# A change to a kernel

A Trainium2 kernel in Tile for eight cores. Each change is traced through the code before it is run; then its result is given, and at the end why.

## The inputs

From the reference program:

~~~python
kernel_name = 'mk_prb_d1_jaxref_r4_b65854'
~~~

The reference program's inputs, by name, type and shape, before any split over the cores:

~~~text
L0_attn_x: bfloat16 [2, 2048, 512]
L0_attn_in_proj_w: bfloat16 [2048, 512]
L0_attn_conv_w: bfloat16 [1024, 4]
L0_attn_conv_b: bfloat16 [1024]
L0_attn_x_proj_w: bfloat16 [1296, 1024]
L0_attn_dt_proj_w: bfloat16 [16, 16]
L0_attn_dt_proj_b: bfloat16 [16]
L0_attn_A_log: bfloat16 [16]
L0_attn_D: bfloat16 [16]
L0_attn_out_proj_w: bfloat16 [512, 1024]
L0_ffn_w1: bfloat16 [1408, 512]
L0_ffn_w2: bfloat16 [1408, 512]
L0_ffn_w3: bfloat16 [512, 1408]
~~~

## The kernel

This version passes the check below. Lines that stand in the diff are not repeated here, as marked.

~~~python
import numpy as np
import ml_dtypes
from concourse import mybir
import concourse.bass as bass
BF = mybir.dt.bfloat16
F32 = mybir.dt.float32
AF = mybir.ActivationFunctionType
OP = mybir.AluOpType
PS = bass.MemoryType.PSUM
AX = mybir.AxisListType
# ... lines 11 to 16 stand in the diff
        "L0_attn_out_proj_w": eight,
    }
def _consts():
    bf = ml_dtypes.bfloat16
# ... lines 21 to 28 stand in the diff
    lsel = np.zeros((8, 512), np.float32)
    for e in range(2):
        for c in range(4):
            lsel[e * 4 + c, c * 128:(c + 1) * 128] = 1.0
    pc = np.zeros((8, 8), np.float32)
    for rank in range(8):
        q = rank % 4
        pc[rank, 0] = 1.0 if q > 0 else 0.0
        for j in range(3):
# ... lines 38 to 129 stand in the diff
                V.bn_stats(out=st[:, t, :], in_=xt[:, t, :])
# ... lines 131 to 138 stand in the diff
                V.tensor_scalar(xn[:, t, :], xt[:, t, :], mv[:, t, 0:1], rstd[:, t:t + 1], OP.subtract, OP.mult)
            xT = P.tile([128, 4, 512], BF, name="xT")
            xTh = P.tile([128, 4, 4], BF, name="xTh")
            for hf in range(2):
                pt = SM.tile([128, 4, 256], BF, name="pt", tag="s")
                for t in range(2):
# ... lines 145 to 151 stand in the diff
            V.tensor_copy(xTh[:], pt[:])
            gs = P.tile([128, 4], F32, name="gs")
            V.memset(gs[:], 0.0)
            junk = P.tile([88, 1408], BF, name="junk", tag="t_xd2")
            for i in range(2):
                A.activation(junk[:, 0:1024].rearrange("p (a b) -> p a b", a=2), nat12[:, 2 * i:2 * i + 2, :], AF.Abs,
                             accum_out=gs[0:88, i:i + 1])
            A.activation(junk[0:64, :], nat3[:], AF.Abs, accum_out=gs[0:64, 2:3])
            bcast(e_gam[:], gs[:])
            mwx = P.tile([128, 8, 128], BF, name="mwx", tag="t_f1")
            mwbc = P.tile([128, 32, 8], BF, name="mwbc")
            pt = SM.tile([128, 8, 32], BF, name="pt", tag="s")
            for kt in range(8):
                T.transpose(pt[:, kt, :], natbc[:, kt * 128:(kt + 1) * 128], ident[0:32, 0:32])
            A.copy(mwbc[:].rearrange("p i k -> p k i"), pt[:])
            bcast(e_wbc[:], mwbc[:].rearrange("p a b -> p (a b)"))
            pt = SM.tile([128, 8, 128], BF, name="pt", tag="s")
            for kt in range(8):
# ... lines 170 to 296 stand in the diff
            T.matmul(pcs[:, 1, :], lhsT=ones[:], rhs=af, start=True, stop=True)
            pct = SM.tile([16, 512], F32, name="pct", tag="s")
            for c in range(4):
# ... lines 300 to 323 stand in the diff
                for g in range(2):
                    gs_ = slice(g * 512, (g + 1) * 512)
                    pm = MM.tile([128, 512], F32, name="pm", tag="m")
                    for kt in range(8):
                        T.matmul(pm[:], lhsT=xbr[:, kt, t * 128:(t + 1) * 128], rhs=wxv[:, 4 * g:4 * g + 4, kt, :],
# ... lines 329 to 377 stand in the diff
                    for kt in range(4):
                        T.matmul(p_[:], lhsT=w12v[:, :, kt, w_, j], rhs=xT[:, kt, :], start=kt == 0, stop=kt == 3)
# ... lines 380 to 401 stand in the diff
            ew = P.tile([128, 3, 16], F32, name="ew")
            V.tensor_scalar(ew[:, 0, :], Tj[1], pcb[:, 4:5], pcb[:, 1:2], OP.mult, OP.add)
            V.scalar_tensor_tensor(ew[:, 0, :], Tj[2], pcb[:, 5:6], ew[:, 0, :], OP.mult, OP.add)
            V.tensor_scalar(ew[:, 1, :], Tj[2], pcb[:, 5:6], pcb[:, 2:3], OP.mult, OP.add)
# ... lines 406 to 446 stand in the diff
~~~

## The check

Each version is built for the chip and then run in the instruction-level simulator with its race detector on. The run must end, and the outputs must be finite and agree with the reference within bounds. A version can fail by a data race, a semaphore race, a deadlock, NaN or inf, wrong values, a read of memory that it has not written, or a refusal by the build. The simulator fills memory that was never written with NaN and refuses most reads of bytes that still belong to an earlier tile. Tile gives a tile its slot at its first write; tiles of one tag take their slots in the order in which the code first writes them, while other ready work may be reordered; a deadlock over slots is found when the kernel is built.

## Change 1, to the kernel above

~~~diff
--- before.py
+++ after.py
@@ -11,6 +11,7 @@
 def input_shard_spec():
     eight = (("core_a", "core_b", "hbm"), None)
     return {
+        "L0_attn_in_proj_w": eight,
         "L0_ffn_w1": eight,
         "L0_ffn_w2": eight,
         "L0_ffn_w3": eight,
@@ -21,8 +22,6 @@
     k = np.arange(128)
     tri = (k[:, None] <= k[None, :]).astype(np.float32)
     cbf = np.concatenate([np.eye(128, dtype=np.float32), tri], axis=1).astype(bf)
-    m = np.arange(1024)
-    hpind = (np.arange(16)[:, None] == (m // 64)[None, :]).astype(bf)
     col = np.arange(2048) // 128
     r = np.arange(64)
     ind = np.where(((r % 32)[:, None] == col[None, :]) & (r % 32 < 16)[:, None], -1.0, 0.0).astype(bf)
@@ -38,92 +37,98 @@
             pc[rank, 1 + j] = 0.0 if j < q else -30000.0
         pc[rank, 4] = 1.0 if q > 1 else 0.0
         pc[rank, 5] = 1.0 if q > 2 else 0.0
-    return tri, cbf, hpind, ind, lsel.astype(bf), pc
+    return tri, cbf, ind, lsel.astype(bf), pc
 def kernel(tc, ins, outs):
     nc = tc.nc
     out = outs[0].rearrange("b s d -> (b s) d")
     x = ins["L0_attn_x"].rearrange("b s d -> (b s) d")
     win, wxp = ins["L0_attn_in_proj_w"], ins["L0_attn_x_proj_w"]
-    tri_d, cbf_d, hpind_d, ind_d, lsel_d, pc_d = (nc.inline_tensor(a, name=n) for a, n in zip(
-        _consts(), ("k_tri", "k_cbf", "k_hpind", "k_ind", "k_lsel", "k_pc")))
+    tri_d, cbf_d, ind_d, lsel_d, pc_d = (nc.inline_tensor(a, name=n) for a, n in zip(
+        _consts(), ("k_tri", "k_cbf", "k_ind", "k_lsel", "k_pc")))
     stg = nc.dram_tensor("stg", [8, 128, 1056], BF)
     cst_d = nc.dram_tensor("cst_d", [2, 16, 512], BF)
     V, A, G, T, S = nc.vector, nc.scalar, nc.gpsimd, nc.tensor, nc.sync
+    def heads(ap, n=8):
+        return ap.rearrange("p (h q) -> p h q", h=n)
+    def over(ap, n=8):
+        return ap.unsqueeze(2).to_broadcast([128, n, 64])
     with (
         tc.tile_pool(name="P", bufs=1) as P,
         tc.tile_pool(name="W", bufs=2) as W,
         tc.tile_pool(name="mm", bufs=5, space=PS) as MM,
         tc.tile_pool(name="sm", bufs=3, space=PS) as SM,
     ):
-        e_winx = P.tile([128, 8, 512], BF, name="e_winx", tag="t_winx")
-        e_winz = P.tile([128, 8, 512], BF, name="e_winz", tag="t_winz")
+        e_win = [P.tile([128, 8, 512], BF, name=f"e_win{i}", tag=f"t_win{i}") for i in range(2)]
         e_wx = P.tile([128, 8, 1024], BF, name="e_wx", tag="t_wx")
         e_wbc = P.tile([128, 8, 256], BF, name="e_wbc", tag="t_m3")
         e_w12 = P.tile([128, 8, 1408], BF, name="e_w12")
         e_w3o = P.tile([128, 8, 1216], BF, name="e_w3o")
         e_gam = P.tile([128, 8, 4], F32, name="e_gam")
         outg = nc.dram_tensor("outg", [4, 8, 128, 512], BF)
-        shared = [e_winx[:], e_winz[:], e_wx[:], e_wbc[:], e_w12[:], e_w3o[:], e_gam[:], stg[:], outg[:]]
-        with tc.collective(replica_groups=[list(range(8))], shared_outs=shared, sems=12) as cc:
+        shared = [e_win[0][:], e_win[1][:], e_wx[:], e_wbc[:], e_w12[:], e_w3o[:], e_gam[:], stg[:], outg[:]]
+        with (
+            tc.collective(replica_groups=[list(range(8))], shared_outs=shared, sems=12) as cc,
+            tc.manual_schedule(engines={mybir.EngineType.PE}),
+        ):
             sems = list(cc.sems)
             def bcast(dst, src, acq=None, pat="R p f -> S p R f"):
                 s = sems.pop(0)
                 inc = cc.remote_dma_broadcast_einops(dst, src, remote_sem=s, repeat=pat)
                 cc.wait_inc(s, inc, acquire=[dst if acq is None else acq])
+            A.preload_act_table_set("natural_log_exp_and_others")
             pid = S.partition_id()
-            xt = P.tile([128, 5, 512], BF, name="xt")
-            V.memset(xt[:, 4, :], 0.0)
-            natw = P.tile([128, 2, 512], BF, name="natw")
+            natw = P.tile([128, 2, 512], BF, name="natw", tag="t_xd0")
             cbf = P.tile([128, 256], BF, name="cbf")
             ident, trib = cbf[:, 0:128], cbf[:, 128:256]
             A.dma_start(out=cbf[:], in_=cbf_d[:, :])
-            S.dma_start(out=natw[:, 0, :], in_=win[bass.ds(pid * 128, 128), :])
-            S.dma_start(out=xt[:, 0:4, :], in_=x[bass.ds(pid * 512, 512), :].rearrange("(t p) d -> p t d", p=128))
+            A.dma_start(out=natw[:], in_=win.rearrange("(i p) d -> p i d", p=128))
+            nat12 = P.tile([88, 4, 512], BF, name="nat12", tag="t_m0")
+            nat3 = P.tile([64, 1408], BF, name="nat3")
+            nato = P.tile([64, 1024], BF, name="nato")
+            xt = P.tile([128, 5, 512], BF, name="xt")
+            V.memset(xt[:, 4, :], 0.0)
+            xr = x[bass.ds(pid * 512, 512), :].rearrange("(t p) d -> p t d", p=128)
+            S.dma_start(out=xt[:, 0:2, :], in_=xr[:, 0:2])
+            S.dma_start(out=xt[:, 2:4, :], in_=xr[:, 2:4])
             S.dma_start(out=xt[0:3, 4, :], in_=x[bass.ds((pid * 512 + 4093) % 4096, 3), :])
             pcb = P.tile([128, 8], F32, name="pcb")
             S.dma_start(out=pcb[:], in_=pc_d[bass.ds(pid, 1), :].to_broadcast([128, 8]))
-            S.dma_start(out=natw[:, 1, :], in_=win[bass.ds(pid * 128 + 1024, 128), :])
-            nat12 = P.tile([88, 4, 512], BF, name="nat12", tag="t_m0")
-            nat3 = P.tile([64, 1408], BF, name="nat3", tag="t_xd1")
-            nato = P.tile([64, 1024], BF, name="nato")
             A.dma_start(out=nat12[:, 0:2, :], in_=ins["L0_ffn_w1"].rearrange("(b p) d -> p b d", p=88))
             A.dma_start(out=nat12[:, 2:4, :], in_=ins["L0_ffn_w2"].rearrange("(b p) d -> p b d", p=88))
             A.dma_start(out=nat3[:], in_=ins["L0_ffn_w3"][:, :])
             natx = P.tile([128, 1024], BF, name="natx", tag="t_f0")
             natbc = P.tile([32, 1024], BF, name="natbc", tag="t_f2")
+            S.dma_start(out=natbc[:], in_=wxp[bass.ds(pid * 32 + 1040, 32), :])
             S.dma_start(out=natx[:], in_=wxp[bass.ds(pid * 128, 128), :])
-            S.dma_start(out=natbc[:], in_=wxp[bass.ds(pid * 32 + 1040, 32), :])
             wdt = P.tile([16, 1024], BF, name="wdt")
-            S.dma_start(out=wdt[:], in_=wxp[1024:1040, :])
             dtwT = P.tile([16, 16], BF, name="dtwT")
             cwb = P.tile([128, 8, 4], BF, name="cwb")
             cbb = P.tile([128, 8], BF, name="cbb")
             rows = P.tile([128, 48], BF, name="rows")
             with nc.allow_non_contiguous_dma(reason="small weights"):
-                S.dma_start(out=dtwT[:], in_=ins["L0_attn_dt_proj_w"].rearrange("h r -> r h"))
                 S.dma_start(out=cwb[:], in_=ins["L0_attn_conv_w"].rearrange("(m p) k -> p m k", p=128))
                 S.dma_start(out=cbb[:], in_=ins["L0_attn_conv_b"][:].rearrange("(m p) -> p m", p=128))
+                S.dma_start(out=wdt[:], in_=wxp[1024:1040, :])
+                S.dma_start(out=dtwT[:], in_=ins["L0_attn_dt_proj_w"].rearrange("h r -> r h"))
             for i, nm in enumerate(("L0_attn_dt_proj_b", "L0_attn_A_log", "L0_attn_D")):
-                A.dma_start(out=rows[:, i * 16:(i + 1) * 16], in_=ins[nm][:].partition_broadcast(128))
-            A.dma_start(out=nato[:], in_=ins["L0_attn_out_proj_w"][:, :])
+                S.dma_start(out=rows[:, i * 16:(i + 1) * 16], in_=ins[nm][:].partition_broadcast(128))
+            S.dma_start(out=nato[:], in_=ins["L0_attn_out_proj_w"][:, :])
             tri = P.tile([128, 128], F32, name="tri")
-            A.dma_start(out=tri[:], in_=tri_d[:, :])
+            S.dma_start(out=tri[:], in_=tri_d[:, :])
             ones = P.tile([128, 128], F32, name="ones")
-            G.memset(ones[:], 1.0)
-            hpind = P.tile([16, 1024], BF, name="hpind")
-            A.dma_start(out=hpind[:], in_=hpind_d[:, :])
+            V.memset(ones[:], 1.0)
             rx = P.tile([72, 2048], BF, name="rx")
-            A.dma_start(out=rx[0:64, :], in_=ind_d[:, :])
+            S.dma_start(out=rx[0:64, :], in_=ind_d[:, :])
             lx = P.tile([72, 512], BF, name="lx")
             V.memset(lx[:], 0.0)
-            A.dma_start(out=lx[64:72, :], in_=lsel_d[:, :])
-            for i, e_w in enumerate((e_winx, e_winz)):
+            S.dma_start(out=lx[64:72, :], in_=lsel_d[:, :])
+            for i in range(2):
                 pt = SM.tile([128, 512], BF, name="pt", tag="s")
                 for kt in range(4):
                     T.transpose(pt[:, kt * 128:(kt + 1) * 128], natw[:, i, kt * 128:(kt + 1) * 128], ident)
                 mw = P.tile([128, 512], BF, name=f"mw{i}")
-                A.copy(mw[:], pt[:])
-                bcast(e_w[:], mw[:])
+                V.tensor_copy(mw[:], pt[:])
+                bcast(e_win[i][:], mw[:])
             st = P.tile([128, 5, 6], F32, name="st")
             mv = P.tile([128, 5, 2], F32, name="mv")
             for t in range(5):
@@ -131,8 +136,8 @@
                 V.bn_aggr(out=mv[:, t, :], in_=st[:, t, :])
             rstd = P.tile([128, 5], F32, name="rstd")
             V.tensor_scalar(rstd[:], mv[:, :, 1], 1e-5, None, OP.add)
-            A.activation(rstd[:], rstd[:], AF.Sqrt)
-            V.reciprocal(rstd[:], rstd[:])
+            A.activation(rstd[:], rstd[:], AF.Ln)
+            A.activation(rstd[:], rstd[:], AF.Exp, scale=-0.5)
             V.tensor_scalar(rstd[:, 4:5], rstd[:, 4:5], pcb[:, 0:1], None, OP.mult)
             xn = P.tile([128, 5, 512], BF, name="xn", tag="t_m2")
             for t in range(5):
@@ -145,7 +150,7 @@
                     for kt in range(4):
                         T.transpose(pt[:, kt, t * 128:(t + 1) * 128],
                                     xn[:, hf * 2 + t, kt * 128:(kt + 1) * 128], ident)
-                V.tensor_copy(xT[:, :, hf * 256:(hf + 1) * 256], pt[:])
+                (A.copy if hf else V.tensor_copy)(xT[:, :, hf * 256:(hf + 1) * 256], pt[:])
             pt = SM.tile([128, 4, 4], BF, name="pt", tag="s")
             for kt in range(4):
                 T.transpose(pt[:, kt, :], xn[0:4, 4, kt * 128:(kt + 1) * 128], ident[0:4, 0:4])
@@ -170,127 +175,116 @@
                 T.transpose(pt[:, kt, :], natx[:, kt * 128:(kt + 1) * 128], ident)
             A.copy(mwx[:], pt[:])
             bcast(e_wx[:], mwx[:].rearrange("p a b -> p (a b)"))
-            dtW = P.tile([128, 8, 16], BF, name="dtW")
-            pw = SM.tile([128, 8, 16], F32, name="pw", tag="s")
-            for kt in range(8):
-                T.matmul(pw[:, kt, :], lhsT=wdt[:, kt * 128:(kt + 1) * 128], rhs=dtwT[:], start=True, stop=True)
-            V.tensor_copy(dtW[:], pw[:])
             cw = P.tile([128, 8, 4], F32, name="cw")
             cb = P.tile([128, 8], F32, name="cb")
             rowf = P.tile([128, 48], F32, name="rowf")
             V.tensor_copy(cw[:], cwb[:])
             V.tensor_copy(cb[:], cbb[:])
             V.tensor_copy(rowf[:], rows[:])
-            Drow = P.tile([128, 1024], BF, name="Drow")
-            G.tensor_copy(Drow[:].rearrange("p (h q) -> p h q", h=16),
-                          rowf[:, 32:48].unsqueeze(2).to_broadcast([128, 16, 64]))
-            ph = SM.tile([128, 8, 4], F32, name="ph", tag="s")
-            for m in range(8):
-                for kt in range(4):
-                    T.matmul(ph[:, m, :], lhsT=e_winx[:, m, kt * 128:(kt + 1) * 128], rhs=xTh[:, kt, :],
-                             start=kt == 0, stop=kt == 3)
-            xh = P.tile([128, 8, 4], BF, name="xh")
-            A.copy(xh[:], ph[:])
+            def wi(z, m, kt):
+                return e_win[m % 2][:, z * 4 + m // 2, kt * 128:(kt + 1) * 128]
+            xb = P.tile([128, 8, 520], BF, name="xb", tag="t_m1")
             xbr = P.tile([128, 8, 512], BF, name="xbr", tag="t_xbr")
-            for m in range(8):
-                pm = MM.tile([128, 512], F32, name="pm", tag="m")
-                for kt in range(4):
-                    T.matmul(pm[:], lhsT=e_winx[:, m, kt * 128:(kt + 1) * 128], rhs=xT[:, kt, :],
-                             start=kt == 0, stop=kt == 3)
-                xb = W.tile([128, 520], BF, name="xb", tag="b1k", bufs=4)
-                A.copy(xb[:, 4:516], pm[:])
-                V.tensor_copy(xb[:, 1:4], xh[:, m, 0:3])
-                acc = W.tile([128, 512], F32, name="acc", tag="f2k", bufs=3)
-                V.tensor_scalar(acc[:], xb[:, 1:513], cw[:, m, 0:1], None, OP.mult)
-                for k in range(1, 4):
-                    V.scalar_tensor_tensor(acc[:], xb[:, 1 + k:513 + k], cw[:, m, k:k + 1], acc[:], OP.mult, OP.add)
-                A.activation(xbr[:, m, :], acc[:], AF.Silu, bias=cb[:, m:m + 1])
             sz = P.tile([128, 8, 512], BF, name="sz")
-            for m in range(8):
-                pm = MM.tile([128, 512], F32, name="pm", tag="m")
-                for kt in range(4):
-                    T.matmul(pm[:], lhsT=e_winz[:, m, kt * 128:(kt + 1) * 128], rhs=xT[:, kt, :],
-                             start=kt == 0, stop=kt == 3)
-                A.activation(sz[:, m, :], pm[:], AF.Silu)
+            dtW = P.tile([128, 8, 16], BF, name="dtW")
+            for par in range(2):
+                ph = SM.tile([128, 4, 4], F32, name="ph", tag="s")
+                for i in range(4):
+                    for kt in range(4):
+                        T.matmul(ph[:, i, :], lhsT=wi(0, 2 * i + par, kt), rhs=xTh[:, kt, :], start=kt == 0, stop=kt == 3)
+                V.tensor_copy(xb[:, par:8:2, 1:4], ph[:, :, 0:3])
+                for i in range(4):
+                    m = 2 * i + par
+                    pm = MM.tile([128, 512], F32, name="pm", tag="m")
+                    for kt in range(4):
+                        T.matmul(pm[:], lhsT=wi(0, m, kt), rhs=xT[:, kt, :], start=kt == 0, stop=kt == 3)
+                    A.copy(xb[:, m, 4:516], pm[:])
+                    acc = W.tile([128, 512], F32, name="acc", tag="f2k", bufs=3)
+                    A.activation(acc[:], pm[:], AF.Identity, scale=cw[:, m, 3:4], bias=cb[:, m:m + 1])
+                    for k in range(3):
+                        V.scalar_tensor_tensor(acc[:], xb[:, m, 1 + k:513 + k], cw[:, m, k:k + 1], acc[:], OP.mult, OP.add)
+                    A.activation(xbr[:, m, :], acc[:], AF.Silu)
+                    pm = MM.tile([128, 512], F32, name="pm", tag="m")
+                    for kt in range(4):
+                        T.matmul(pm[:], lhsT=wi(1, m, kt), rhs=xT[:, kt, :], start=kt == 0, stop=kt == 3)
+                    A.activation(sz[:, m, :], pm[:], AF.Silu)
+            pw = SM.tile([128, 8, 16], F32, name="pw", tag="s")
+            for kt in range(8):
+                T.matmul(pw[:, kt, :], lhsT=wdt[:, kt * 128:(kt + 1) * 128], rhs=dtwT[:], start=True, stop=True)
+            V.tensor_copy(dtW[:], pw[:])
             gsum = P.tile([128, 4], F32, name="gsum")
+            thr = P.tile([128, 4], F32, name="thr")
+            nthr = P.tile([128, 4], F32, name="nthr")
             V.tensor_reduce(gsum[:], e_gam[:].rearrange("p r k -> p k r"), AX.X, OP.add)
             pg = SM.tile([128, 4], F32, name="pg", tag="s")
             T.matmul(pg[:], lhsT=ones[:], rhs=gsum[:], start=True, stop=True)
-            thr = P.tile([128, 4], F32, name="thr")
-            nthr = P.tile([128, 4], F32, name="nthr")
             V.tensor_scalar(thr[:], pg[:], 1.0 / 720896.0, 1e-8, OP.mult, OP.add)
             V.tensor_scalar(nthr[:], thr[:], -0.5, None, OP.mult)
             V.tensor_scalar(thr[:], thr[:], 0.5, None, OP.mult)
-            q12 = P.tile([88, 4, 512], BF, name="q12", tag="t_m1")
-            q3 = P.tile([64, 1408], BF, name="q3", tag="t_xd0")
-            for i in range(2):
-                w_ = nat12[:, 2 * i:2 * i + 2, :]
-                q_ = q12[:, 2 * i:2 * i + 2, :]
-                V.tensor_scalar(q_, w_, thr[0:88, i:i + 1], None, OP.is_gt)
-                V.scalar_tensor_tensor(q_, w_, nthr[0:88, i:i + 1], q_, OP.is_lt, OP.subtract)
-            V.tensor_scalar(q3[:], nat3[:], thr[0:64, 2:3], None, OP.is_gt)
-            V.scalar_tensor_tensor(q3[:], nat3[:], nthr[0:64, 2:3], q3[:], OP.is_lt, OP.subtract)
-            mw12 = P.tile([128, 16, 4, 2, 11], BF, name="mw12", tag="t_xd2")
-            for hf in range(2):
-                pt = SM.tile([128, 2, 352], BF, name="pt", tag="s")
-                for k in range(2):
-                    kt = hf * 2 + k
-                    for a in range(4):
-                        T.transpose(pt[:, k, a * 88:(a + 1) * 88], q12[:, a, kt * 128:(kt + 1) * 128], ident[0:88, 0:88])
-                    V.tensor_scalar(mw12[:, :, kt].rearrange("p i w j -> p w i j"),
-                                    pt[:, k, :].rearrange("p (w i j) -> p w i j", w=2, i=16), -1.0, None, OP.mult)
-            bcast(e_w12[:], mw12[:].rearrange("p a b c d -> p (a b c d)"))
-            mw3o = P.tile([128, 19, 64], BF, name="mw3o", tag="t_xd3")
-            q3v = q3[:].rearrange("p (h j) -> p j h", j=11)
-            pt = SM.tile([128, 11, 64], BF, name="pt", tag="s")
-            for j in range(11):
-                T.transpose(pt[:, j, :], q3v[:, j], ident[0:64, 0:64])
-            V.tensor_scalar(mw3o[:, 0:11, :], pt[:], -0.5, None, OP.mult)
-            pt = SM.tile([128, 8, 64], BF, name="pt", tag="s")
-            for j in range(8):
-                T.transpose(pt[:, j, :], nato[:, j * 128:(j + 1) * 128], ident[0:64, 0:64])
-            V.tensor_copy(mw3o[:, 11:19, :], pt[:])
-            bcast(e_w3o[:], mw3o[:].rearrange("p a b -> p (a b)"))
+            qt = P.tile([88, 3456], BF, name="qt", tag="t_win1")
+            q12 = qt[:, 0:2048].rearrange("p (a b) -> p a b", a=4)
+            q3 = qt[0:64, 2048:3456]
+            def quant12():
+                for i in range(2):
+                    w_ = nat12[:, 2 * i:2 * i + 2, :]
+                    q_ = q12[:, 2 * i:2 * i + 2, :]
+                    V.tensor_scalar(q_, w_, thr[0:88, i:i + 1], None, OP.is_gt)
+                    V.scalar_tensor_tensor(q_, w_, nthr[0:88, i:i + 1], q_, OP.is_lt, OP.subtract)
+                mw12 = P.tile([128, 16, 4, 2, 11], BF, name="mw12", tag="t_m3")
+                for hf in range(2):
+                    pt = SM.tile([128, 2, 352], BF, name="pt", tag="s")
+                    for k in range(2):
+                        kt = hf * 2 + k
+                        for a in range(4):
+                            T.transpose(pt[:, k, a * 88:(a + 1) * 88], q12[:, a, kt * 128:(kt + 1) * 128],
+                                        ident[0:88, 0:88])
+                        V.tensor_scalar(mw12[:, :, kt].rearrange("p i w j -> p w i j"),
+                                        pt[:, k, :].rearrange("p (w i j) -> p w i j", w=2, i=16), -1.0, None, OP.mult)
+                bcast(e_w12[:], mw12[:].rearrange("p a b c d -> p (a b c d)"))
+            def quant3():
+                V.tensor_scalar(q3[:], nat3[:], thr[0:64, 2:3], None, OP.is_gt)
+                V.scalar_tensor_tensor(q3[:], nat3[:], nthr[0:64, 2:3], q3[:], OP.is_lt, OP.subtract)
+                mw3o = P.tile([128, 19, 64], BF, name="mw3o", tag="t_m1")
+                q3v = q3[:].rearrange("p (h j) -> p j h", j=11)
+                pt = SM.tile([128, 11, 64], BF, name="pt", tag="s")
+                for j in range(11):
+                    T.transpose(pt[:, j, :], q3v[:, j], ident[0:64, 0:64])
+                V.tensor_scalar(mw3o[:, 0:11, :], pt[:], -0.5, None, OP.mult)
+                pt = SM.tile([128, 8, 64], BF, name="pt", tag="s")
+                for j in range(8):
+                    T.transpose(pt[:, j, :], nato[:, j * 128:(j + 1) * 128], ident[0:64, 0:64])
+                A.copy(mw3o[:, 11:19, :], pt[:])
+                bcast(e_w3o[:], mw3o[:].rearrange("p a b -> p (a b)"))
+            wxv = e_wx[:].rearrange("p r (k c) -> p r k c", k=8)
+            wbcv = e_wbc[:].rearrange("p r (i k) -> p (r i) k", k=8)
+            kord = (0, 2, 4, 6, 1, 3, 5, 7)
             pd = SM.tile([128, 4, 16], F32, name="pd", tag="s")
             for t in range(4):
-                for kt in range(8):
+                for kt in kord:
                     T.matmul(pd[:, t, :], lhsT=xbr[:, kt, t * 128:(t + 1) * 128], rhs=dtW[:, kt, :],
                              start=kt == 0, stop=kt == 7)
-            wxv = e_wx[:].rearrange("p r (k c) -> p r k c", k=8)
-            wbcv = e_wbc[:].rearrange("p r (i k) -> p (r i) k", k=8)
+            v = P.tile([128, 4, 16], F32, name="v")
+            V.tensor_tensor(v[:], pd[:], rowf[:, 0:16].unsqueeze(1).to_broadcast([128, 4, 16]), OP.add)
+            av = P.tile([128, 4, 16], F32, name="av")
+            nA = P.tile([128, 16], F32, name="nA")
+            A.activation(nA[:], rowf[:, 16:32], AF.Exp)
+            A.activation(av[:], v[:], AF.Abs)
+            A.activation(av[:], av[:], AF.Exp, scale=-1.0)
+            A.activation(av[:], av[:], AF.Ln, bias=1.0)
+            dt = P.tile([128, 4, 16], F32, name="dt")
+            V.scalar_tensor_tensor(dt[:], v[:], 0.0, av[:], OP.max, OP.add)
+            a_ = P.tile([128, 4, 16], F32, name="a_")
+            V.scalar_tensor_tensor(a_[:], dt[:], -1.0, nA[:].unsqueeze(1).to_broadcast([128, 4, 16]), OP.mult, OP.mult)
             bc = []
             for i in range(2):
                 pm = MM.tile([128, 512], F32, name="pm", tag="m")
-                for kt in range(8):
+                for kt in kord:
                     T.matmul(pm[:], lhsT=wbcv[:, i * 128:(i + 1) * 128, kt], rhs=xbr[:, kt, :],
                              start=kt == 0, stop=kt == 7)
                 t_ = P.tile([128, 512], BF, name=f"bc{i}")
                 A.copy(t_[:], pm[:])
                 bc.append(t_)
             BT, CT = bc
-            Btok = P.tile([128, 4, 128], BF, name="Btok")
-            pt = SM.tile([128, 4, 128], BF, name="pt", tag="s")
-            for c in range(4):
-                T.transpose(pt[:, c, :], BT[:, c * 128:(c + 1) * 128], ident)
-            V.tensor_copy(Btok[:], pt[:])
-            Gm = P.tile([128, 4, 128], BF, name="Gm")
-            pgm = SM.tile([128, 4, 128], F32, name="pgm", tag="s")
-            for c in range(4):
-                cs_ = slice(c * 128, (c + 1) * 128)
-                T.matmul(pgm[:, c, :], lhsT=BT[:, cs_], rhs=CT[:, cs_], start=True, stop=True)
-            V.tensor_tensor(Gm[:], pgm[:], trib.unsqueeze(1).to_broadcast([128, 4, 128]), OP.mult)
-            v = P.tile([128, 4, 16], F32, name="v")
-            V.tensor_tensor(v[:], pd[:], rowf[:, 0:16].unsqueeze(1).to_broadcast([128, 4, 16]), OP.add)
-            av = P.tile([128, 4, 16], F32, name="av")
-            A.activation(av[:], v[:], AF.Abs)
-            A.activation(av[:], av[:], AF.Exp, scale=-1.0)
-            A.activation(av[:], av[:], AF.Ln, bias=1.0)
-            dt = P.tile([128, 4, 16], F32, name="dt")
-            V.scalar_tensor_tensor(dt[:], v[:], 0.0, av[:], OP.max, OP.add)
-            nA = P.tile([128, 16], F32, name="nA")
-            A.activation(nA[:], rowf[:, 16:32], AF.Exp)
-            a_ = P.tile([128, 4, 16], F32, name="a_")
-            V.scalar_tensor_tensor(a_[:], dt[:], -1.0, nA[:].unsqueeze(1).to_broadcast([128, 4, 16]), OP.mult, OP.mult)
             pcs = SM.tile([128, 2, 64], F32, name="pcs", tag="s")
             af = a_[:].rearrange("p c h -> p (c h)")
             T.matmul(pcs[:, 0, :], lhsT=tri[:], rhs=af, start=True, stop=True)
@@ -300,24 +294,33 @@
                 T.matmul(pct[:, c * 128:(c + 1) * 128], lhsT=a_[:, c, :], rhs=tri[:], start=True, stop=True)
             cs = P.tile([128, 2, 64], F32, name="cs")
             V.tensor_copy(cs[:], pcs[:])
-            wdec = P.tile([128, 64], F32, name="wdec")
-            V.tensor_tensor(wdec[:], cs[:, 1, :], cs[:, 0, :], OP.subtract)
-            A.activation(wdec[:], wdec[:], AF.Exp)
-            dch = P.tile([128, 4, 16], F32, name="dch")
-            A.activation(dch[:].rearrange("p c h -> p (c h)"), cs[:, 1, :], AF.Exp)
-            msg = P.tile([128, 1056], BF, name="msg")
-            V.tensor_reduce(msg[:, 1024:1056].bitcast(F32), cs[:, 1, :].rearrange("p (c h) -> p h c", c=4), AX.X, OP.add)
             V.tensor_copy(lx[0:16, :], pct[:])
             V.tensor_tensor(lx[32:48, :], pct[:], lx[0:16, :], OP.subtract)
-            ecs = P.tile([16, 512], BF, name="ecs")
-            A.activation(ecs[:], pct[:], AF.Exp)
             S.dma_start(out=cst_d[0], in_=lx[0:16, :])
             S.dma_start(out=cst_d[1], in_=lx[32:48, :])
             for e in range(2):
                 S.dma_start(out=rx[64 + 4 * e:68 + 4 * e, :].rearrange("c (h l) -> c h l", h=16),
                             in_=cst_d[e].rearrange("h (c l) -> c h l", c=4))
-            Xdt, Xw, DX = [], [], []
-            for t in range(4):
+            wdec = P.tile([128, 64], F32, name="wdec")
+            V.tensor_tensor(wdec[:], cs[:, 1, :], cs[:, 0, :], OP.subtract)
+            A.activation(wdec[:], wdec[:], AF.Exp)
+            wdt_ = P.tile([128, 64], F32, name="wdt_")
+            V.tensor_tensor(wdt_[:], wdec[:], dt[:].rearrange("p c h -> p (c h)"), OP.mult)
+            dch = P.tile([128, 4, 16], F32, name="dch")
+            A.activation(dch[:].rearrange("p c h -> p (c h)"), cs[:, 1, :], AF.Exp)
+            ecs = P.tile([128, 64], F32, name="ecs")
+            A.activation(ecs[:], cs[:, 0, :], AF.Exp)
+            msg = P.tile([128, 1056], BF, name="msg")
+            V.tensor_reduce(msg[:, 1024:1056].bitcast(F32), cs[:, 1, :].rearrange("p (c h) -> p h c", c=4), AX.X, OP.add)
+            pch = P.tile([128, 4, 16], F32, name="pch")
+            V.tensor_copy(pch[:, 1, :], cs[:, 1, 0:16])
+            for c in range(2, 4):
+                V.tensor_tensor(pch[:, c, :], pch[:, c - 1, :], cs[:, 1, (c - 1) * 16:c * 16], OP.add)
+            A.activation(pch[:, 1:4, :], pch[:, 1:4, :], AF.Exp)
+            Drow = P.tile([128, 1024], BF, name="Drow")
+            G.tensor_copy(heads(Drow[:], 16), over(rowf[:, 32:48], 16))
+            Xdt, Xw, DX, F, M = [], [], [], [None], []
+            def x_proj(t):
                 xd = P.tile([128, 1024], BF, name=f"xd{t}", tag=f"t_xd{t}")
                 xw = P.tile([128, 1024], BF, name=f"xw{t}", tag=f"t_xw{t}")
                 dx = P.tile([128, 1024], BF, name=f"dx{t}")
@@ -329,49 +332,42 @@
                                  start=kt == 0, stop=kt == 7)
                     xp = W.tile([128, 512], BF, name="xp", tag="b1k", bufs=4)
                     A.copy(xp[:], pm[:])
-                    V.tensor_tensor(xd[:, gs_].rearrange("p (h q) -> p h q", h=8), pm[:].rearrange("p (h q) -> p h q", h=8),
-                                    dt[:, t, 8 * g:8 * g + 8].unsqueeze(2).to_broadcast([128, 8, 64]), OP.mult)
-                    G.tensor_tensor(xw[:, gs_].rearrange("p (h q) -> p h q", h=8),
-                                    xd[:, gs_].rearrange("p (h q) -> p h q", h=8),
-                                    wdec[:, t * 16 + 8 * g:t * 16 + 8 * g + 8].unsqueeze(2).to_broadcast([128, 8, 64]), OP.mult)
+                    hs = slice(t * 16 + 8 * g, t * 16 + 8 * g + 8)
+                    V.tensor_tensor(heads(xw[:, gs_]), heads(pm[:]), over(wdt_[:, hs]), OP.mult)
+                    V.tensor_tensor(heads(xd[:, gs_]), heads(pm[:]), over(dt[:, t, 8 * g:8 * g + 8]), OP.mult)
                     G.tensor_tensor(dx[:, gs_], xp[:], Drow[:, gs_], OP.mult)
                 Xdt.append(xd)
                 Xw.append(xw)
                 DX.append(dx)
-            F = [None]
-            for c in range(4):
+            def state(c):
                 dst = msg[:, 0:1024] if c == 3 else P.tile([128, 1024], BF, name=f"F{c + 1}", tag=f"t_f{c}")[:]
                 for g in range(2):
                     gs_ = slice(g * 512, (g + 1) * 512)
                     pm = MM.tile([128, 512], F32, name="pm", tag="m")
                     T.matmul(pm[:], lhsT=Btok[:, c, :], rhs=Xw[c][:, gs_], start=True, stop=True)
                     if c == 0:
-                        V.tensor_copy(dst[:, gs_], pm[:])
+                        A.copy(dst[:, gs_], pm[:])
                     else:
                         tmp = W.tile([128, 512], F32, name="ftmp", tag="f2k", bufs=3)
-                        V.tensor_tensor(tmp[:].rearrange("p (h q) -> p h q", h=8),
-                                        F[c][:, gs_].rearrange("p (h q) -> p h q", h=8),
-                                        dch[:, c, 8 * g:8 * g + 8].unsqueeze(2).to_broadcast([128, 8, 64]), OP.mult)
+                        G.tensor_tensor(heads(tmp[:]), heads(F[c][:, gs_]), over(dch[:, c, 8 * g:8 * g + 8]), OP.mult)
                         V.tensor_tensor(dst[:, gs_], tmp[:], pm[:], OP.add)
                 F.append(dst)
-            bcast(stg[:], msg[:], pat="R p f -> S R p f")
-            M = []
-            for c in range(4):
-                mt = P.tile([128, 2048], BF, name=f"M{c}", tag=f"t_m{c}")
-                for g in range(4):
-                    gs_ = slice(g * 512, (g + 1) * 512)
-                    pm = MM.tile([128, 512], F32, name="pm", tag="m")
-                    T.matmul(pm[:], lhsT=lx[:, c * 128:(c + 1) * 128], rhs=rx[:, gs_], start=True, stop=True)
-                    r_ = W.tile([128, 512], F32, name="r_", tag="f2k", bufs=3)
-                    A.activation(r_[:], pm[:], AF.Relu, scale=-1.0)
-                    l_ = W.tile([128, 512], BF, name="l_", tag="b1k", bufs=4)
-                    A.activation(l_[:], r_[:], AF.Exp, scale=-1.0)
-                    V.tensor_tensor(mt[:, gs_].rearrange("p (h l) -> p h l", h=4), l_[:].rearrange("p (h l) -> p h l", h=4),
-                                    Gm[:, c, :].unsqueeze(1).to_broadcast([128, 4, 128]), OP.mult)
-                M.append(mt)
+            def scores(i):
+                c, g = divmod(i, 4)
+                if g == 0:
+                    M.append(P.tile([128, 2048], BF, name=f"M{c}", tag=f"t_m{(0, 2, 3, 1)[c]}"))
+                gs_ = slice(g * 512, (g + 1) * 512)
+                pm = MM.tile([128, 512], F32, name="pm", tag="m")
+                T.matmul(pm[:], lhsT=lx[:, c * 128:(c + 1) * 128], rhs=rx[:, gs_], start=True, stop=True)
+                r_ = W.tile([128, 512], F32, name="r_", tag="f2k", bufs=3)
+                A.activation(r_[:], pm[:], AF.Relu, scale=-1.0)
+                l_ = W.tile([128, 512], BF, name="l_", tag="b1k", bufs=4)
+                A.activation(l_[:], r_[:], AF.Exp, scale=-1.0)
+                V.tensor_tensor(heads(M[c][:, gs_], 4), heads(l_[:], 4),
+                                Gm[:, c, :].unsqueeze(1).to_broadcast([128, 4, 128]), OP.mult)
             hid = P.tile([128, 11, 512], BF, name="hid", tag="t_wx")
             w12v = e_w12[:].rearrange("p r (i k w j) -> p (r i) k w j", k=4, w=2, j=11)
-            for j in range(11):
+            def ffn(j):
                 p1 = MM.tile([128, 512], F32, name="pm", tag="m")
                 p2 = MM.tile([128, 512], F32, name="pm", tag="m")
                 for w_, p_ in ((0, p1), (1, p2)):
@@ -380,22 +376,36 @@
                 th = W.tile([128, 512], BF, name="th", tag="b1k", bufs=4)
                 A.activation(th[:], p1[:], AF.Tanh, scale=0.5)
                 V.scalar_tensor_tensor(hid[:, j, :], th[:], 1.0, p2[:], OP.add, OP.mult)
-            YdS = P.tile([128, 8, 512], BF, name="YdS", tag="t_winx")
-            EsS = P.tile([128, 8, 512], BF, name="EsS", tag="t_winz")
-            for j in range(8):
-                py = MM.tile([128, 512], F32, name="pm", tag="m")
-                for c in range(4):
-                    cs_ = slice(c * 128, (c + 1) * 128)
-                    T.matmul(py[:, cs_], lhsT=DX[c][:, j * 128:(j + 1) * 128], rhs=ident, start=True, stop=False,
-                             skip_group_check=True)
-                    for h2 in range(2):
-                        h = 2 * j + h2
-                        T.matmul(py[64 * h2:64 * h2 + 64, cs_], lhsT=Xdt[c][:, h * 64:(h + 1) * 64],
-                                 rhs=M[c][:, h * 128:(h + 1) * 128], start=False, stop=True, skip_group_check=True)
-                V.tensor_tensor(YdS[:, j, :], py[:], sz[:, j, :], OP.mult)
-                pe = MM.tile([128, 512], F32, name="pm", tag="m")
-                T.matmul(pe[:], lhsT=hpind[:, j * 128:(j + 1) * 128], rhs=ecs[:], start=True, stop=True)
-                V.tensor_tensor(EsS[:, j, :], pe[:], sz[:, j, :], OP.mult)
+            x_proj(0)
+            Btok = P.tile([128, 4, 128], BF, name="Btok")
+            pt = SM.tile([128, 4, 128], BF, name="pt", tag="s")
+            for c in range(4):
+                T.transpose(pt[:, c, :], BT[:, c * 128:(c + 1) * 128], ident)
+            A.copy(Btok[:], pt[:])
+            Gm = P.tile([128, 4, 128], BF, name="Gm")
+            pgm = SM.tile([128, 4, 128], F32, name="pgm", tag="s")
+            for c in range(4):
+                cs_ = slice(c * 128, (c + 1) * 128)
+                T.matmul(pgm[:, c, :], lhsT=BT[:, cs_], rhs=CT[:, cs_], start=True, stop=True)
+            V.tensor_tensor(Gm[:], pgm[:], trib.unsqueeze(1).to_broadcast([128, 4, 128]), OP.mult)
+            quant12()
+            x_proj(1)
+            state(0)
+            quant3()
+            x_proj(2)
+            state(1)
+            for i in range(3):
+                scores(i)
+            x_proj(3)
+            state(2)
+            for i in range(3, 6):
+                scores(i)
+            ffn(0)
+            state(3)
+            bcast(stg[:], msg[:], pat="R p f -> S R p f")
+            for j in range(1, 11):
+                ffn(j)
+                scores(5 + j)
             sin = P.tile([128, 3, 1056], BF, name="sin")
             S.dma_start(out=sin[:], in_=stg[bass.ds((pid // 4) * 4, 3), :, :].rearrange("r p f -> p r f"))
             Tj = [sin[:, j, 1024:1056].bitcast(F32) for j in range(3)]
@@ -406,41 +416,78 @@
             V.tensor_scalar(ew[:, 2, :], Tj[2], 0.0, pcb[:, 3:4], OP.mult, OP.add)
             A.activation(ew[:], ew[:], AF.Exp)
             Sc = [P.tile([128, 1024], BF, name=f"S{c}", tag=f"t_xw{c}") for c in range(4)]
-            def hp(ap):
-                return ap.rearrange("p (h q) -> p h q", h=16)
-            def bch(ap):
-                return ap.unsqueeze(2).to_broadcast([128, 16, 64])
-            t0 = W.tile([128, 1024], F32, name="t0")
-            t1 = W.tile([128, 1024], F32, name="t0")
-            V.tensor_tensor(hp(t0[:]), hp(sin[:, 0, 0:1024]), bch(ew[:, 0, :]), OP.mult)
-            G.tensor_tensor(hp(t1[:]), hp(sin[:, 1, 0:1024]), bch(ew[:, 1, :]), OP.mult)
-            V.tensor_tensor(t0[:], t0[:], t1[:], OP.add)
-            t2 = W.tile([128, 1024], F32, name="t0")
-            G.tensor_tensor(hp(t2[:]), hp(sin[:, 2, 0:1024]), bch(ew[:, 2, :]), OP.mult)
-            V.tensor_tensor(Sc[0][:], t0[:], t2[:], OP.add)
+            for g in range(2):
+                gs_ = slice(g * 512, (g + 1) * 512)
+                hg = slice(8 * g, 8 * g + 8)
+                tj = []
+                for j in range(3):
+                    t_ = W.tile([128, 512], F32, name="t0", tag="f2s", bufs=6)
+                    (G if j == 1 else V).tensor_tensor(heads(t_[:]), heads(sin[:, j, gs_]), over(ew[:, j, hg]), OP.mult)
+                    tj.append(t_)
+                V.tensor_tensor(tj[0][:], tj[0][:], tj[2][:], OP.add)
+                V.tensor_tensor(Sc[0][:, gs_], tj[0][:], tj[1][:], OP.add)
             for c in range(1, 4):
-                t_ = W.tile([128, 1024], F32, name="t0")
-                V.tensor_tensor(hp(t_[:]), hp(Sc[0][:]) if c == 1 else hp(pf[:]), bch(dch[:, c - 1, :]), OP.mult)
-                V.tensor_tensor(Sc[c][:], t_[:], F[c], OP.add)
-                pf = t_
+                for g in range(2):
+                    gs_ = slice(g * 512, (g + 1) * 512)
+                    E = V if g == 0 or c == 1 else G
+                    t_ = W.tile([128, 512], F32, name="t0", tag="f2s", bufs=6)
+                    E.tensor_tensor(heads(t_[:]), heads(Sc[0][:, gs_]), over(pch[:, c, 8 * g:8 * g + 8]), OP.mult)
+                    E.tensor_tensor(Sc[c][:, gs_], t_[:], F[c][:, gs_], OP.add)
             Yg = P.tile([128, 8, 512], BF, name="Yg", tag="t_xbr")
-            for j in range(8):
-                po = MM.tile([128, 512], F32, name="pm", tag="m")
-                for c in range(4):
-                    cs_ = slice(c * 128, (c + 1) * 128)
-                    T.matmul(po[:, cs_], lhsT=Sc[c][:, j * 128:(j + 1) * 128], rhs=CT[:, cs_], start=True, stop=True)
-                yt = W.tile([128, 512], BF, name="yt", tag="b1k", bufs=4)
-                V.tensor_tensor(yt[:], po[:], EsS[:, j, :], OP.mult)
-                V.tensor_tensor(Yg[:, j, :], yt[:], YdS[:, j, :], OP.add)
             w3v = e_w3o[:].rearrange("p r (j i) -> p j r i", j=19)
             outv = out.rearrange("(r t p) d -> t r p d", t=4, p=128)
-            for t in range(4):
+            YX = []
+            YXall = P.tile([128, 4, 1024], BF, name="yx", tag="t_win0")
+            def y_off(c):
+                yx = YXall[:, c, :]
+                for g in range(2):
+                    gs_ = slice(g * 512, (g + 1) * 512)
+                    po = MM.tile([128, 512], F32, name="pm", tag="m")
+                    T.matmul(po[:], lhsT=CT[:, c * 128:(c + 1) * 128], rhs=Sc[c][:, gs_], start=True, stop=True)
+                    yt = W.tile([128, 512], BF, name="yt", tag="b1k", bufs=4)
+                    V.tensor_tensor(heads(yt[:]), heads(po[:]), over(ecs[:, c * 16 + 8 * g:c * 16 + 8 * g + 8]), OP.mult)
+                    G.tensor_tensor(yx[:, gs_], yt[:], DX[c][:, gs_], OP.add)
+                YX.append(yx)
+            def y_all(c):
+                cs_ = slice(c * 128, (c + 1) * 128)
+                for hf in range(2):
+                    py = MM.tile([128, 4, 128], F32, name="py", tag="m")
+                    for jj in range(4):
+                        j = 4 * hf + jj
+                        T.matmul(py[:, jj, :], lhsT=YX[c][:, j * 128:(j + 1) * 128], rhs=ident, start=True, stop=False,
+                                 skip_group_check=True)
+                        for h2 in range(2):
+                            h = 2 * j + h2
+                            T.matmul(py[64 * h2:64 * h2 + 64, jj, :], lhsT=Xdt[c][:, h * 64:(h + 1) * 64],
+                                     rhs=M[c][:, h * 128:(h + 1) * 128], start=False, stop=True, skip_group_check=True)
+                    V.tensor_tensor(Yg[:, 4 * hf:4 * hf + 4, cs_], py[:], sz[:, 4 * hf:4 * hf + 4, cs_], OP.mult)
+            PO = []
+            def ffn_down(t):
                 po = MM.tile([128, 512], F32, name="pm", tag="m")
                 for j in range(11):
                     T.matmul(po[:], lhsT=hid[:, j, t * 128:(t + 1) * 128], rhs=w3v[:, j], start=j == 0, stop=False)
+                PO.append(po)
+            def o_proj(t):
+                po = PO[t]
                 for j in range(8):
                     T.matmul(po[:], lhsT=Yg[:, j, t * 128:(t + 1) * 128], rhs=w3v[:, 11 + j], start=False, stop=j == 7)
                 o_ = W.tile([128, 512], BF, name="o_", tag="b1k", bufs=4)
                 V.tensor_tensor(o_[:], po[:], xt[:, t, :], OP.add)
                 bcast(outg[t], o_[:], pat="R p f -> S R p f")
                 S.dma_start(out=outv[t], in_=outg[t])
+            y_off(0)
+            ffn_down(0)
+            y_off(1)
+            y_all(0)
+            ffn_down(1)
+            y_off(2)
+            y_all(1)
+            o_proj(0)
+            ffn_down(2)
+            y_off(3)
+            y_all(2)
+            o_proj(1)
+            ffn_down(3)
+            y_all(3)
+            o_proj(2)
+            o_proj(3)
~~~

### Trace

1. The hunks in order.
- Spec and consts: in_proj_w is sharded by eight; `hpind` goes.
- Head: `e_win[0..1]` on t_win0/t_win1; PE is under `manual_schedule`; an activation table is preloaded; `natw` moves to t_xd0, `nat3` to its own tag; DMAs move between queues.
- Norm: Sqrt and reciprocal become Ln and Exp.
- Projection and conv: `xb` is one tile on t_m1, and `wi` indexes weights.
- Quantising: `qt` on t_win1, `mw12` on t_m3, `mw3o` on t_m1; both become functions.
- Scan: `wdt_`, `pch`, token-major `ecs`; x_proj, state, scores and ffn interleaved.
- Tail: `f2s` with 6 slots, `YXall` on t_win0, held `PO` banks, y_off, y_all, o_proj.

2. Weight indexing. Each core holds 256 of 2048 rows, so `"(i p) d -> p i d", p=128` gives i=2, filling natw [128,2,512]. Rank r, half i, is row chunk 2r+i, and the broadcast puts it at `e_win[i][:, r]`. `wi` reads `e_win[m % 2][:, z * 4 + m // 2]`, chunk 2(4z+m//2)+m%2 = 8z+m. For z=0, m=0 that is 0; m=5 gives 5; z=1, m=7 gives 15. This matches the old x rows (pid*128) and z rows (+1024).

3. Norm. exp(-0.5·ln(var+1e-5)) equals 1/sqrt. Could Ln see zero on the padding rows? `V.memset(xt[:, 4, :], 0.0)` gives variance 0, then 1e-5 is added, so the value is finite (about 316) and multiplies zero rows.

4. Conv. Columns 1:4 of `xb[:, m]` come from `xb[:, par:8:2, 1:4]` (rows 0,2,4,6 for par=0, four rows, against ph's four) and 4:516 from `A.copy`. Taps k=0..2 read 1:513, 2:514, 3:515, all written. Tap 3, formerly 4:516, is `scale=cw[:, m, 3:4]` on pm, and the bias enters there, so the later Silu needs none. Column 0 is never read.

5. Tags, first write against last read of the predecessor.
- t_win1: `qt` takes 3456·2 = 6912 of 8192 bytes; quant12 comes after all `wi` reads.
- t_m1: xb, then mw3o in quant3 (after conv), then M3 at scores(12).
- t_m3: e_wbc read by the bc matmuls, then mw12, then M2 at scores(8). t_m0: nat12's last read is in quant12, before scores(0). t_m2: xn, then M1.
- t_wx: e_wx is read to the end of x_proj(3), which precedes ffn(0), the first write of hid. t_xw: state(c) precedes Sc[c].
- t_xd0: natw, then xd0. t_xd2: junk, then xd2.
- t_win0: YXall in y_off(0), after all projections.
Could a peer's broadcast land in a reused slot? Each `bcast` waits its full increment with `acquire=[dst]` before the first local read, and each of these destinations is sent to once. No late write remains.

6. Semaphores: win0, win1, gam, wbc, wx, w12, w3o, stg, four outg = 12, against `sems=12`. Each pops its own.

7. Space, bytes per partition.
- t_win0/1 16384, t_wx 16384, t_m3 4096, e_w12 22528, e_w3o 19456, e_gam 128: 78976.
- t_xd0 2048, cbf 512, t_m0 4096, nat3 2816, nato 2048, xt 5120, pcb 32, t_f0 and t_f2 4096, wdt 2048, small weights 224, tri and ones 1024, rx 4096, lx 1024: 29184, so 108160.
- mw0/1 2048, statistics 224, t_m2 5120, xT 4096, xTh and gs 64, t_xd2 2816, t_f1 2048, mwbc 512: 125088.
- cw, cb, rowf 352; t_m1 8320; t_xbr and sz 16384; dtW and gsum/thr/nthr 352; v to a_ 1088; BT and CT 2048; cs 512; wdec, wdt_, dch, ecs, pch 1280; msg 2112; Drow 2048: 159584.
- xd1 and xd3 4096, xw 8192, dx 8192, Btok and Gm 2048, sin 6336, ew 192: 188640.
- W: f2k 6144, b1k 4096, f2s 12288: 211168.
The Trainium skill's SBUF page gives about 208 KiB usable, 212992. It fits with 1824 bytes left; small builder constants should not use that.

8. PSUM: 5+3 = 8 banks. Tail: y_off(0) uses two `m` slots and frees them; ffn_down(0) holds one; y_off(1) and y_all(0) pass through two each; ffn_down(1) holds a second; y_off(2) and y_all(1) pass; o_proj(0) frees the first. At most two are held, then PO1 and PO2, then PO2 and PO3, leaving three. Would a strict rotation return PO0's slot to ffn_down(1) before o_proj(0)? It would, but slots come from a free pool, so a free one serves.

9. PE in program order. Does any PE instruction wait on something produced only by later PE work? pd needs dtW (pw is earlier); pcs needs a_ from pd; state(0) needs Btok and xw0, both earlier; scores need Gm and rx; ffn(0) needs e_w12, whose senders' transposes are earlier on every core. The e_gam sums use no matmul before the send. Executing the code serially satisfies every slot, and `s` never has more than three live tiles. `f2s` has three live per g. No cycle appears.

10. Matmul flags. `kord` begins with 0 and ends with 7, matching `start=kt == 0, stop=kt == 7`. In y_all, py is [128,4,128] fp32, one bank. For jj=0 the identity matmul starts over 128 partitions, then two 64-partition adds follow. For jj=1 the start clears the bank's bits, but the PSUM page says data is kept, and jj=0 is complete. The last jj behaves the same. No group is reopened after a later start. po held in PO runs from j=0 start through `stop=j == 7` in its own bank, so nothing else clears it.

11. Algebra. `po` = CTᵀ·Sc is [token, feature]; `ecs` = exp(cs[:,0]) is indexed c*16+h, per token. YX adds DX, and the identity matmul transposes it, so Yg = (off + D·x + diagonal)·sz, the old sum. pch[1]=T0, pch[2]=T0+T1, pch[3]=T0+T1+T2, exponentiated: the old chained product. `pch[:, 0]` is unwritten; reads use c from 1 and the Exp takes 1:4. wdt_ = wdec·dt gives the old xw. scores run 0–2, 3–5, then 5+j for j=1..10, that is 6..15: all sixteen.

12. Engines. New GpSimd operations read F, dch, sin, ew, Sc, pch, t_, yt, DX: all SBUF. VectorE takes at most one PSUM input in each new form. Its two-SBUF-input forms start at partition 0. A and V both read pm in x_proj; Tile orders a same-bank pair, as the PSUM page's collision rule demands.

13. Closures: Btok and Gm are assigned before state(0) and scores(0) run; M grows at i=0,4,8,12; F[c] exists when state(c) reads it. The preload call's own rules are not stated in the Trainium skill.

14. Weighing. No fault was found. The riskiest new access is the held `PO` accumulation among y_off and y_all under fixed PE order; `o_proj(0)` before `ffn_down(2)` keeps two banks held. The second risk is space, with 1824 bytes left by the sum in step 7. The forecast is a pass.

Verdict before the run: it passes the check (chance of passing: 82 in 100).

### Result

The version passed the check.

## Why change 1 passed

A near version deadlocked:

~~~text
concourse.bass_interp.DeadlockException: Deadlock detected!
Tile q3_477 (needed by I-692, InstTensorScalarPtr from kernel.py::244) is waiting for a slot of tag 't_xd0' of pool 'P' (bufs=1); all of that tag's slots are held by xd0_580.
Tile xd1_654 (needed by I-669, InstTensorTensor from kernel.py::336) is waiting for a slot of tag 't_xd1' of pool 'P' (bufs=1); all of that tag's slots are held by nat3_126.
If the tiles on a line above must be live at the same time, raise bufs= for their tag or give some of them another tag.
[cut]
~~~

From that version to this one:

~~~diff
--- before.py
+++ after.py
@@ -78,5 +78,5 @@
             A.preload_act_table_set("natural_log_exp_and_others")
             pid = S.partition_id()
-            natw = P.tile([128, 2, 512], BF, name="natw")
+            natw = P.tile([128, 2, 512], BF, name="natw", tag="t_xd0")
             cbf = P.tile([128, 256], BF, name="cbf")
             ident, trib = cbf[:, 0:128], cbf[:, 128:256]
@@ -84,5 +84,5 @@
             A.dma_start(out=natw[:], in_=win.rearrange("(i p) d -> p i d", p=128))
             nat12 = P.tile([88, 4, 512], BF, name="nat12", tag="t_m0")
-            nat3 = P.tile([64, 1408], BF, name="nat3", tag="t_xd1")
+            nat3 = P.tile([64, 1408], BF, name="nat3")
             nato = P.tile([64, 1024], BF, name="nato")
             xt = P.tile([128, 5, 512], BF, name="xt")
@@ -222,6 +222,7 @@
             V.tensor_scalar(nthr[:], thr[:], -0.5, None, OP.mult)
             V.tensor_scalar(thr[:], thr[:], 0.5, None, OP.mult)
-            q12 = P.tile([88, 4, 512], BF, name="q12", tag="t_win1")
-            q3 = P.tile([64, 1408], BF, name="q3", tag="t_xd0")
+            qt = P.tile([88, 3456], BF, name="qt", tag="t_win1")
+            q12 = qt[:, 0:2048].rearrange("p (a b) -> p a b", a=4)
+            q3 = qt[0:64, 2048:3456]
             def quant12():
                 for i in range(2):
@@ -230,5 +231,5 @@
                     V.tensor_scalar(q_, w_, thr[0:88, i:i + 1], None, OP.is_gt)
                     V.scalar_tensor_tensor(q_, w_, nthr[0:88, i:i + 1], q_, OP.is_lt, OP.subtract)
-                mw12 = P.tile([128, 16, 4, 2, 11], BF, name="mw12", tag="t_xd2")
+                mw12 = P.tile([128, 16, 4, 2, 11], BF, name="mw12", tag="t_m3")
                 for hf in range(2):
                     pt = SM.tile([128, 2, 352], BF, name="pt", tag="s")
@@ -244,5 +245,5 @@
                 V.tensor_scalar(q3[:], nat3[:], thr[0:64, 2:3], None, OP.is_gt)
                 V.scalar_tensor_tensor(q3[:], nat3[:], nthr[0:64, 2:3], q3[:], OP.is_lt, OP.subtract)
-                mw3o = P.tile([128, 19, 64], BF, name="mw3o", tag="t_xd3")
+                mw3o = P.tile([128, 19, 64], BF, name="mw3o", tag="t_m1")
                 q3v = q3[:].rearrange("p (h j) -> p j h", j=11)
                 pt = SM.tile([128, 11, 64], BF, name="pt", tag="s")
~~~

The place most likely to break was a one-slot tag of pool `P` shared by two tiles whose uses interleave now that `quant12`, `quant3` and `x_proj` are called in turn. Tiles of one tag are first written in code order, so in a one-slot tag a later tile waits until the earlier one's last access is done.

In the near version `q3` had `tag="t_xd0"` and `nat3` had `tag="t_xd1"`. The code runs `x_proj(0)`, `quant12()`, `x_proj(1)`, `state(0)`, `quant3()`. So xd0 took its slot before q3's first write, and xd0's last read is in `y_all(0)`, which comes after `quant3()` in the code. xd1 was first written in `x_proj(1)` while `quant3` still had to read nat3. The message names both waits: q3_477 behind xd0_580, and xd1_654 behind nat3_126.

In this version `nat3` has a tag of its own, and `q3 = qt[0:64, 2048:3456]` lies in `qt` on t_win1. That tag's earlier tile is last read by the `wi` matmuls, which precede `quant12`. `mw12` and `mw3o` also left t_xd2 and t_xd3, for t_m3 and t_m1, whose earlier tiles are finished by then. The message does not name those two. natw, now on t_xd0, is read only by the early transposes.

The rule on slots comes from the message and the stated Tile behaviour.

On a chip. No chip run of this version is shown, and a pass in the simulator leaves that open.

The trace in hindsight. The forecast was right. Step 5 decided it: it places qt, mw12, mw3o, natw and xd0 in order on their tags. It passes over nat3, whose own tag removes one of the two reported waits; step 1 mentions that tag, and step 7 counts its 2816 bytes.

Step 7's total, 211168, holds on a recount. Its "small weights 224" is dtwT 32, cwb 64, cbb 16 padded to 32, and rows 96. `YXall` reuses t_win0 and rightly adds nothing. That the version fits is confirmed by the build.

Step 8's free-pool answer is right, since Tile allots slots from a free pool; the pass agrees, as this build found no deadlock. The preload doubt in step 13 is settled for the simulator only.

To carry over. When stages are split into functions and interleaved, list for each one-slot tag the last read of the earlier tile and the first write of the later one in the new call order, including tiles loaded far ahead such as `nat3`.
